# A change to a kernel

A Trainium2 kernel in raw Bass for eight cores. Each change is traced through the code before it is run; then its result is given, and at the end why.

## The inputs

From the reference program:

~~~python
kernel_name = 'mk_sandwich_d1_jaxref_1024_f8de48'
def setup_inputs(seed: int = 0):
    np.random.seed(seed)
    _w = jnp.asarray
    def _L0_attn_setup():
        import math
        import jax, jax.numpy as jnp
        import numpy as np
        NUM_HEAD = 16
        BLOCK_SIZE = 2048
        def get_slopes(n):
            def pow2(n):
                start = 2 ** (-2 ** (-(math.log2(n) - 3)))
                return [start * start ** i for i in range(n)]
            if math.log2(n).is_integer():
                return pow2(n)
            c = 2 ** math.floor(math.log2(n))
            return pow2(c) + get_slopes(2 * c)[0::2][:n - c]
        key = jax.random.key(seed)
        ks = jax.random.split(key, 5)
        B, T, C = (4, 2048, 1024)
        x = jax.random.normal(ks[0], (B, T, C), dtype=jnp.float32)
        Wq = 0.02 * jax.random.normal(ks[1], (C, C), dtype=jnp.float32)
        Wk = 0.02 * jax.random.normal(ks[2], (C, C), dtype=jnp.float32)
        Wv = 0.02 * jax.random.normal(ks[3], (C, C), dtype=jnp.float32)
        Wo = 0.02 * jax.random.normal(ks[4], (C, C), dtype=jnp.float32)
        return {'x': x, 'Wq': Wq, 'Wk': Wk, 'Wv': Wv, 'Wo': Wo}
    _L0_attn_in = _L0_attn_setup()
    def _L0_ffn_setup():
        import jax, jax.numpy as jnp
        import numpy as np
        E = 8
        TOP_K = 2
        LN_EPS = 1e-05
        def _layernorm(x, g, b):
            mu = jnp.mean(x, axis=-1, keepdims=True)
            var = jnp.var(x, axis=-1, keepdims=True)
            return (x - mu) * jax.lax.rsqrt(var + LN_EPS) * g + b
        key = jax.random.key(seed)
        ks = jax.random.split(key, 4)
        B, T, H, HF = (4, 2048, 1024, 2048)
        s_in = 1.0 / np.sqrt(H)
        s_hid = 1.0 / np.sqrt(HF)
        return {'x': jax.random.normal(ks[0], (B, T, H), dtype=jnp.float32), 'ln_g': jnp.ones((H,), dtype=jnp.float32), 'ln_b': jnp.zeros((H,), dtype=jnp.float32), 'rW': jax.random.normal(ks[1], (H, E), dtype=jnp.float32) * s_in, 'rb': jnp.zeros((E,), dtype=jnp.float32), 'W1': jax.random.normal(ks[2], (E, H, HF), dtype=jnp.float32) * s_in, 'b1': jnp.zeros((E, HF), dtype=jnp.float32), 'W2': jax.random.normal(ks[3], (E, HF, H), dtype=jnp.float32) * s_hid, 'b2': jnp.zeros((E, H), dtype=jnp.float32)}
    _L0_ffn_in = _L0_ffn_setup()
    _d = {
        "L0_attn_x": _L0_attn_in["x"],
        "L0_attn_Wq": _L0_attn_in["Wq"],
        "L0_attn_Wk": _L0_attn_in["Wk"],
        "L0_attn_Wv": _L0_attn_in["Wv"],
        "L0_attn_Wo": _L0_attn_in["Wo"],
        "L0_ffn_ln_g": _L0_ffn_in["ln_g"],
        "L0_ffn_ln_b": _L0_ffn_in["ln_b"],
        "L0_ffn_rW": _L0_ffn_in["rW"],
        "L0_ffn_rb": _L0_ffn_in["rb"],
        "L0_ffn_W1": _L0_ffn_in["W1"],
        "L0_ffn_b1": _L0_ffn_in["b1"],
        "L0_ffn_W2": _L0_ffn_in["W2"],
        "L0_ffn_b2": _L0_ffn_in["b2"],
    }
    _x0 = _d["L0_attn_x"]
    _d["L0_attn_x"] = jax.random.normal(jax.random.fold_in(jax.random.key(seed), 1), (8, 2048, 1024), dtype=_x0.dtype)
    del _x0
    return _d
~~~

## The kernel

This version passes the check below. Parts that the changes do not touch are left out, as marked.

~~~python
import math
import contextlib
import numpy as np
import concourse.bass as bass
import concourse.mybir as mybir
from concourse.bass_utils import run_bass_kernel_spmd
F32 = mybir.dt.float32
BF16 = mybir.dt.bfloat16
I32 = mybir.dt.int32
AF = mybir.ActivationFunctionType
ALU = mybir.AluOpType
AX = mybir.AxisListType.X
C = 1024
NH = 16
E = 8
HF = 2048
EPS = 1e-5
T = 2048
NC4 = 4
NPL = 23
BSZ = 256
TABR = 7 * 2048 + NPL * BSZ
SPARE = 256
KB = 1024
GRP = []
# ... lines 26 to 30 left out
NST = _f
NIT = NST + 2
NG = len(GRP)
STEP = [(g, kb) for g in range(NG) for kb in range(GRP[g][3])]
SUBW = [128, 256] + [512] * 6
PLN = 3
def _slopes(n):
    start = 2 ** (-(2 ** (-(math.log2(n) - 3))))
    return [start * start ** i for i in range(n)]
def _mask_counts():
    cnt, n = {}, 0
    for s, (g, kb) in enumerate(STEP):
        if kb >= 4 * GRP[g][0]:
            n += 1
            cnt[s] = n
    return cnt
class Plan:
    def __init__(self):
# ... lines 49 to 59 left out
        for g in range(NG):
# ... lines 61 to 73 left out
            for j, it in enumerate(its):
# ... lines 75 to 78 left out
                for (k, i, npart) in mine:
# ... lines 80 to 82 left out
                    if i == npart - 1:
                        self.end[it].append(self.num[k])
                        if k[0] == "O" and k[2] == 1:
                            o = k[1]
                            for nm, dl in (("sa", 1), ("r1", 3), ("x1", 4), ("sx", 5), ("r2", 7), ("u", 8), ("z", 9)):
                                self.pos[nm].setdefault(it + dl, []).append(o)
                            due.append([it + 11, ("Z", o)])
                        if k[0] == "X" and k[1] >= 5:
                            t = k[1]
                            for nm, dl in (("lns", -5), ("lnr", -3), ("lnz", -2)):
                                self.pos[nm].setdefault(max(it + dl, 0), []).append(t)
        assert not due, due
    def add(self, k):
        self.num[k] = len(self.unit)
        self.unit.append(k)
    def whole(self, it, k):
        self.add(k)
        npart = 4 if k[0] in "QKVO" else 1
        for i in range(npart):
            self.at[it].append((self.num[k], i, npart))
        self.end[it].append(self.num[k])
    def special(self, it, due):
        for d in sorted(due):
            if d[0] <= it:
                due.remove(d)
                kind, o = d[1]
                self.whole(it, d[1])
                if kind == "Z":
                    due.append([it + 3, ("R", o)])
                if kind == "R":
                    self.pos["e2"].setdefault(it + 2, []).append(o)
                    due.append([it + 3, ("P", o)])
                return
    def spread(self, c, p):
        o0 = 4 * (c - 1)
        t0 = 4 * (c + 1)
        if c == 0:
            return {0: [("V", t, 1) for t in range(4)] + [("X", 4)], 1: [("X", 5), ("V", 4, 0)],
                    2: [("X", 6), ("V", 4, 1)], 3: [("X", 7), ("V", 5, 0)], 4: [("V", 5, 1), ("V", 6, 0)],
                    5: [("V", 6, 1)], 6: [("V", 7, 0)], 7: [("V", 7, 1)]}[p]
        if c < 3:
            return {0: [("X", t0)],
                    1: [("X", t0 + 1), ("O", o0, 0), ("O", o0, 1)],
                    2: [("X", t0 + 2), ("V", t0, 0), ("V", t0, 1)],
# ... lines 127 to 131 left out
        if p in (1, 2, 4, 5):
            i = {1: 0, 2: 1, 4: 2, 5: 3}[p]
            return [("O", o0 + i, 0), ("O", o0 + i, 1)]
        return []
def build_core_program():
    nc = bass.Bass("TRN2", target_bir_lowering=False)
    def din(name, shape, dt):
        return nc.dram_tensor(name, shape, dt, kind="ExternalInput").ap()
    def dscr(name, shape, dt):
        return nc.dram_tensor(name, shape, dt, kind="Internal").ap()
# ... lines 142 to 156 left out
    y_out = nc.dram_tensor("y", [T, C], F32, kind="ExternalOutput").ap()
# ... lines 158 to 163 left out
    U = pl.unit
    N = pl.num
    MK = _mask_counts()
    slope = _slopes(NH)
    BLK = [p // 2 + (12 if p % 2 else 0) for p in range(NPL)]
    es = contextlib.ExitStack()
    with es:
        arena = es.enter_context(nc.sbuf_tensor("arena", [128, 208 * KB - 256], mybir.dt.uint8))
        base = nc.lookup_mloc(arena).addr
        def vt(name, shape, dt, off):
            return nc.alloc_sbuf_tensor_at(name, shape, dt, offset=base + off)
        WQ = vt("WQ", [128, 8192], BF16, 0)
        WK = vt("WK", [128, 8192], BF16, 16 * KB)
        WV = vt("WV", [128, 8192], BF16, 32 * KB)
        z1T = [vt("z1Ta", [128, 4096], BF16, 48 * KB), vt("z1Tb", [128, 4096], BF16, 56 * KB)]
        kT = vt("kT", [128, 16384], BF16, 64 * KB)
        VS = vt("VS", [128, 16384], BF16, 96 * KB)
        FS = vt("FS", [128, 1024], BF16, 128 * KB)
        WO = vt("WO", [128, 8192], BF16, 132 * KB)
# ... lines 183 to 193 left out
        CB = 204 * KB
# ... lines 195 to 213 left out
        tzT = [vt("tzT%d" % i, [128, 1024], BF16, (104 + 2 * i) * KB) for i in range(4)]
        tst = vt("tst", [128, 128], F32, 112 * KB)
        trs = vt("trs", [128, 512], F32, 113 * KB)
        tpos = vt("tpos", [128, 8], I32, 115 * KB)
        tdat = vt("tdat", [128, 16], F32, 115 * KB + 64)
        xsc = vt("xsc", [128, 1024], F32, 116 * KB)
        W1s = [vt("W1a", [128, 16384], BF16, 0), vt("W1b", [128, 16384], BF16, 64 * KB)]
        W2s = [vt("W2a", [128, 16384], BF16, 32 * KB), vt("W2b", [128, 16384], BF16, 96 * KB)]
        yb = [vt("yb%d" % i, [128, 2048], F32, (132 + 8 * i) * KB) for i in range(2)]
        hT = vt("hT", [128, 4096], BF16, 148 * KB)
        b2s = [vt("b2a", [128, 1024], F32, 156 * KB), vt("b2b", [128, 1024], F32, 160 * KB)]
        zg = [vt("zg%d" % i, [128, 2048], BF16, (164 + 4 * i) * KB) for i in range(3)]
        zT = [vt("zTa", [128, 2048], BF16, 176 * KB), vt("zTb", [128, 2048], BF16, 180 * KB)]
        b1s = [vt("b1s%d" % i, [128, 16], F32, 186 * KB + 64 * i) for i in range(3)]
        lst = [vt("lst%d" % i, [128, 4], F32, 187 * KB + 32 * i) for i in range(6)]
        toki = [vt("toki%d" % i, [128, 2], I32, 188 * KB + 32 * i) for i in range(6)]
        idx = vt("idx", [128, 7 * NPL], I32, 189 * KB)
        fst = vt("fst", [128, 16 * 20], F32, 190 * KB)
        x1f = vt("x1f", [128, 16384], F32, 64 * KB)
        accf = vt("accf", [128, 16384], F32, 0)
        ident = bfc[:, 0:128]
        ones = bfc[:, 128:256]
        cmask = bfc[:, 256:384]
        rev = cst[:, 0:8]
        kcst = cst[:, 8:16]
        bidx = cst[:, 16:16 + NPL]
        pcol = cst[:, 40:41]
        gcol = cst[:, 41:49]
        bcol = cst[:, 49:57]
        rbrow = cst[:, 57:65]
        tokf = cst[:, 65:81]
        PB = [es.enter_context(nc.psum_tensor("pb%d" % i, [128, 512], F32)) for i in range(8)]
        def pbf(i):
            return PB[i][:, :].bitcast(BF16)
        def ap(t, off, dims):
            a = t if isinstance(t, bass.AP) else t[:, :]
            return bass.AP(tensor=a.tensor, offset=a.offset + off, ap=[a.ap[0]] + dims)
        def sem(name):
            return es.enter_context(nc.semaphore(name))
        s_c, s_c2, s_small = sem("s_c"), sem("s_c2"), sem("s_small")
        s_init = sem("s_init")
        s_xh = [sem("s_xh%d" % i) for i in range(4)]
        s_x, s_st, s_rq, s_z1 = sem("s_x"), sem("s_st"), sem("s_rq"), sem("s_z1")
        s_wq, s_wk = [sem("s_wq%d" % i) for i in range(8)], [sem("s_wk%d" % i) for i in range(8)]
        s_wv, s_wo = [sem("s_wv0"), sem("s_wv1")], sem("s_wo")
        s_fu = sem("s_fu")
        s_f = [sem("s_f0"), sem("s_f1")]
        s_sc, s_ex, s_mk, s_pv = sem("s_sc"), sem("s_ex"), sem("s_mk"), sem("s_pv")
        s_dn, s_nm, s_rc, s_at = sem("s_dn"), sem("s_nm"), sem("s_rc"), sem("s_at")
        s_sa, s_r1, s_x1, s_sx, s_r2, s_u, s_z = (sem("s_sa"), sem("s_r1"), sem("s_x1"), sem("s_sx"), sem("s_r2"),
                                                  sem("s_u"), sem("s_z"))
        s_x0, s_x1s, s_us, s_zs = sem("s_x0"), sem("s_x1s"), sem("s_us"), sem("s_zs")
        s_m, s_d, s_e2, s_ps = sem("s_m"), sem("s_d"), sem("s_e2"), sem("s_ps")
        s_tab, s_ttab = [sem("s_tab0"), sem("s_tab1")], sem("s_ttab")
        s_dd = sem("s_dd")
        s_tx0 = [sem("s_tx0%d" % i) for i in range(4)]
        s_to, s_tsa, s_ta, s_tx, s_tsx, s_tr2, s_tu, s_tz_ = (sem("s_to"), sem("s_tsa"), sem("s_ta"), sem("s_tx"),
                                                             sem("s_tsx"), sem("s_tr2"), sem("s_tu"), sem("s_tz"))
        s_tzt, s_tze, s_trt, s_tlg, s_tm, s_td, s_te2, s_tp, s_tps = (
            sem("s_tzt"), sem("s_tze"), sem("s_trt"), sem("s_tlg"), sem("s_tm"), sem("s_td"), sem("s_te2"),
            sem("s_tp"), sem("s_tps"))
        s_idx = sem("s_idx")
        s_wf = [[sem("s_wf%d_%d" % (h, q)) for q in range(8)] for h in range(2)]
        s_ls = [sem("s_ls%d" % i) for i in range(6)]
        s_li = sem("s_li")
        s_zg = [sem("s_zg%d" % i) for i in range(3)]
        s_b1 = [sem("s_b1%d" % i) for i in range(3)]
        s_b2 = [sem("s_b20"), sem("s_b21")]
        s_t, s_te, s_h, s_ge, s_m2, s_ye, s_y, s_ad = (sem("s_t"), sem("s_te"), sem("s_h"), sem("s_ge"), sem("s_m2"),
                                                       sem("s_ye"), sem("s_y"), sem("s_ad"))
        s_x1l = [sem("s_x1l%d" % i) for i in range(4)]
        s_al = [sem("s_al%d" % i) for i in range(8)]
        s_fs, s_fr, s_fo, s_yo = sem("s_fs"), sem("s_fr"), sem("s_fo"), sem("s_yo")
        def evacuated(e, n):
            e.wait_ge(s_f[n % 2], n // 2 + 1)
        def off0(s):
            g, kb = STEP[s]
            return max(0, kb - 4 * GRP[g][0]) * 128
        block = es.enter_context(nc.Block())
        @block.sync
        def _(e):
            e.dma_start(out=xh[0][:, :], in_=x_in[0:128, :]).then_inc(s_xh[0], 16)
            e.dma_start(out=cst[:, :], in_=cst_in).then_inc(s_c, 16)
            e.dma_start(out=bfc[:, :], in_=bfc_in).then_inc(s_c, 16)
            for t in range(1, 4):
                e.dma_start(out=xh[t][:, :], in_=x_in[t * 128:(t + 1) * 128, :]).then_inc(s_xh[t], 16)
            e.dma_start(out=FS[:, :], in_=f_in).then_inc(s_c2, 16)
            e.dma_start(out=rwf[:, :], in_=rw_in).then_inc(s_c2, 16)
            e.dma_start(out=xr[:, :], in_=x_in[512:640, :]).then_inc(s_x, 16)
            e.dma_start(out=tab, in_=tab0_in).then_inc(s_dd, 16)
            e.dma_start(out=zd[T:T + SPARE, :], in_=z0_in).then_inc(s_dd, 16)
            e.dma_start(out=accd[T:T + SPARE, :], in_=x_in[0:SPARE, :]).then_inc(s_dd, 16)
            for it in range(NIT + 6):
                for t in pl.pos["lns"].get(it + 4, []) if it else \
                        [t for k in range(5) for t in pl.pos["lns"].get(k, [])]:
                    e.wait_ge(s_z1, t)
                    e.dma_start(out=xr[:, :], in_=x_in[t * 128:(t + 1) * 128, :]).then_inc(s_x, 16)
                for o in pl.pos["sa"].get(it, []):
                    if o >= 2:
                        e.wait_ge(s_x1s, 16 * (o - 1))
                        e.wait_ge(s_u, o - 1)
                    e.dma_start(out=xt_[o % 2][:, :], in_=x_in[o * 128:(o + 1) * 128, :]).then_inc(s_x0, 16)
                for o in pl.pos["x1"].get(it - 1, []):
                    e.wait_ge(s_x1, o + 1)
                    e.dma_start(out=x1d[o * 128:(o + 1) * 128, :], in_=xt_[o % 2][:, :]).then_inc(s_x1s, 16)
                    e.wait_ge(s_x1s, 16 * (o + 1))
                for o in pl.pos["z"].get(it - 1, []):
                    e.wait_ge(s_u, o + 1)
                    e.dma_start(out=accd[o * 128:(o + 1) * 128, :], in_=at_[o % 2][:, :]).then_inc(s_us, 16)
                    e.wait_ge(s_z, o + 1)
                    e.dma_start(out=zd[o * 128:(o + 1) * 128, :], in_=zt[:, :]).then_inc(s_zs, 16)
                    e.wait_ge(s_us, 16 * (o + 1))
                    e.wait_ge(s_zs, 16 * (o + 1))
            e.wait_ge(s_sc, 2 * NST)
            for i in range(4):
                e.dma_start(out=tx[i][:, :], in_=x_in[(12 + i) * 128:(13 + i) * 128, :]).then_inc(s_tx0[i], 16)
            for i in range(4):
                o = 12 + i
                e.wait_ge(s_tx, i + 1)
                e.dma_start(out=x1d[o * 128:(o + 1) * 128, :], in_=tx[i][:, :]).then_inc(s_x1s, 16)
                e.wait_ge(s_tz_, i + 1)
                e.dma_start(out=zd[o * 128:(o + 1) * 128, :], in_=tz[i][:, :]).then_inc(s_zs, 16)
                e.wait_ge(s_tu, i + 1)
                e.dma_start(out=accd[o * 128:(o + 1) * 128, :], in_=ta[i][:, :]).then_inc(s_us, 16)
            e.wait_ge(s_x1s, 16 * 16)
            e.wait_ge(s_m2, 16 * 22)
            for k in range(4):
                e.dma_start(out=x1f[:, k * 4096:(k + 1) * 4096].rearrange("p (t c) -> p t c", t=4),
                            in_=x1d[k * 512:(k + 1) * 512, :].rearrange("(t p) c -> p t c", p=128)
                            ).then_inc(s_x1l[k], 16)
            e.wait_ge(s_m2, 16 * 23)
            e.wait_ge(s_ad, 32 * NPL)
            for k in range(8):
                e.dma_start(out=accf[:, k * 2048:(k + 1) * 2048].rearrange("p (t c) -> p t c", t=2),
                            in_=accd[k * 256:(k + 1) * 256, :].rearrange("(t p) c -> p t c", p=128)
                            ).then_inc(s_al[k], 16)
            for t in range(16):
                e.wait_ge(s_fo, t + 1)
                e.dma_start(out=y_out[t * 128:(t + 1) * 128, :], in_=accf[:, t * 1024:(t + 1) * 1024]
                            ).then_inc(s_yo, 16)
            e.wait_ge(s_yo, 16 * 16)
        @block.gpsimd
        def _(e):
            def wqk(dc):
                e.dma_start(out=WQ[:, dc * 1024:(dc + 1) * 1024], in_=wq_in[:, dc, :]).then_inc(s_wq[dc], 16)
                e.dma_start(out=WK[:, dc * 1024:(dc + 1) * 1024], in_=wk_in[:, dc, :]).then_inc(s_wk[dc], 16)
            last_w = e.to_reg(E * 512 - 1)
            last_b2 = e.to_reg(E - 1)
            wqk(0)
            for half in range(2):
                e.dma_start(out=WV[:, :].rearrange("p (cc d) -> p cc d", cc=8)[:, :, half * 512:(half + 1) * 512],
# ... lines 365 to 386 left out
            for q in range(4):
                e.dma_start(out=W1s[0][:, q * 4096:(q + 1) * 4096], in_=w1_in[q * 128:(q + 1) * 128, :]
                            ).then_inc(s_wf[0][q], 16)
            for q in range(4):
# ... lines 391 to 398 left out
            def list_gather(p):
                e.indirect_dma_start(out=lst[p % 6][:, :], out_offset=None, in_=tab4,
                                     in_offset=bass.IndirectOffsetOnAxis(idx[:, p:p + 1], 0)).then_inc(s_ls[p % 6], 16)
            def z_gather(p):
                e.wait_ge(s_li, p + 1)
                if p >= 3:
                    e.wait_ge(s_t, 2 * (p - 2))
                for i in range(2):
                    e.indirect_dma_start(out=zg[p % 3][:, i * 1024:(i + 1) * 1024], out_offset=None, in_=zd,
                                         in_offset=bass.IndirectOffsetOnAxis(toki[p % 6][:, i:i + 1], 0)).then_inc(s_zg[p % 3], 16)
            def b1_gather(p):
                if p >= 3:
                    e.wait_ge(s_ge, 16 * (p - 2))
                e.indirect_dma_start(out=b1s[p % 3][:, :], out_offset=None, in_=b1_in,
                                     in_offset=bass.IndirectOffsetOnAxis(idx[:, 6 * NPL + p:6 * NPL + p + 1], 0)).then_inc(s_b1[p % 3], 16)
            def b2_gather(p):
                if p >= 2:
                    e.wait_ge(s_y, p - 1)
                e.indirect_dma_start(out=b2s[p % 2][:, :], out_offset=None, in_=b2_in,
                                     in_offset=bass.IndirectOffsetOnAxis(idx[:, 5 * NPL + p:5 * NPL + p + 1], 0),
                                     bounds_check=last_b2, oob_is_err=False).then_inc(s_b2[p % 2], 16)
            def w_gather(p, q):
# ... lines 421 to 427 left out
                col = (1 + q % 4) * NPL + p
                dst = W1s[h] if q < 4 else W2s[h]
                e.indirect_dma_start(out=dst[:, (q % 4) * 4096:(q % 4 + 1) * 4096], out_offset=None, in_=src,
                                     in_offset=bass.IndirectOffsetOnAxis(idx[:, col:col + 1], 0),
                                     bounds_check=last_w, oob_is_err=False).then_inc(s_wf[h][q], 16)
            def y_scatter(p):
                e.wait_ge(s_y, p + 1)
                if p >= 1:
                    e.wait_ge(s_ad, 32 * p)
                for i in range(2):
                    e.indirect_dma_start(out=accd, out_offset=bass.IndirectOffsetOnAxis(toki[p % 6][:, i:i + 1], 0),
                                         in_=yb[p % 2][:, i * 1024:(i + 1) * 1024], in_offset=None,
                                         compute_op=ALU.add).then_inc(s_ad, 16)
# ... lines 441 to 474 left out
        def _(e):
            def unit_part(n, i, npart):
# ... lines 477 to 488 left out
                elif kind in "QK":
                    c, dc = k[1], k[2]
                    W = WQ if kind == "Q" else WK
# ... lines 492 to 495 left out
                    for cc in range(lo, hi):
                        r = e.matmul(PB[bk][:, :], W[:, dc * 1024 + cc * 128:dc * 1024 + cc * 128 + 128],
                                     z1T[c % 2][:, cc * 512:(cc + 1) * 512], start=(cc == 0), stop=(cc == 7))
                elif kind == "V":
                    t, half = k[1], k[2]
                    c, j = t // 4, t % 4
# ... lines 502 to 504 left out
                    for cc in range(lo, hi):
                        r = e.matmul(PB[bk][:, :], z1T[c % 2][:, cc * 512 + j * 128:cc * 512 + j * 128 + 128],
                                     WV[:, cc * 1024 + half * 512:cc * 1024 + half * 512 + 512],
                                     start=(cc == 0), stop=(cc == 7))
                elif kind == "O":
                    o, half = k[1], k[2]
                    c, j = o // 4, o % 4
# ... lines 512 to 514 left out
                    for cc in range(lo, hi):
                        r = e.matmul(PB[bk][:, :], aT[c % 2][:, cc * 512 + j * 128:cc * 512 + j * 128 + 128],
                                     WO[:, cc * 1024 + half * 512:cc * 1024 + half * 512 + 512],
                                     start=(cc == 0), stop=(cc == 7))
                elif kind == "Z":
                    o = k[1]
                    e.wait_ge(s_z, o + 1)
                    for cc in range(8):
                        r = e.transpose(pbf(bk)[:, cc * 128:(cc + 1) * 128], zt[:, cc * 128:(cc + 1) * 128], ident)
                elif kind == "R":
                    o = k[1]
                    evacuated(e, N[("Z", o)])
                    for cc in range(8):
                        r = e.matmul(PB[bk][:, 0:8], zTr[:, cc * 128:(cc + 1) * 128], rwg[:, cc * 8:cc * 8 + 8],
                                     start=(cc == 0), stop=(cc == 7))
                elif kind == "P":
                    o = k[1]
                    e.wait_ge(s_m, o + 1)
                    e.matmul(PB[bk][:, 0:8], cmask, mcur[:, 0:8], start=True, stop=False)
                    r = e.matmul(PB[bk][:, 0:8], ones, mrun[:, :], start=False, stop=True)
                elif kind == "C":
                    e.wait_ge(s_init, 1)
                    for cc in range(8):
# ... lines 538 to 555 left out
            def weighted(s):
                g, kb = STEP[s]
                c, p, f, kn = GRP[g]
                q0 = off0(s)
                if kb == 0 and g >= 1:
                    e.wait_ge(s_dn, g)
                    e.wait_ge(s_nm, g)
                if g == 0:
                    evacuated(e, N[("V", kb, 0)])
                if kb == 0 and c == 0 and p == 4:
                    for t in range(4):
                        evacuated(e, N[("V", t, 1)])
                if kb == 0 and c >= 1 and p == 0:
                    for t in range(4 * c, 4 * c + 4):
                        evacuated(e, N[("V", t, 0)])
# ... lines 571 to 589 left out
            for it in range(NIT):
                if it < NST:
                    scores(it)
                for (n, i, npart) in pl.at[it]:
                    unit_part(n, i, npart)
                if it >= 2:
                    weighted(it - 2)
            nfu = len(U)
            tbk = [(0, 1), (2, 3), (6, 7), (4, 5)]
            def out_part(i, lo, hi):
                for cc in range(lo, hi):
                    for half in range(2):
                        r = e.matmul(PB[tbk[i][half]][:, :], aT[1][:, cc * 512 + i * 128:cc * 512 + i * 128 + 128],
                                     WO[:, cc * 1024 + half * 512:cc * 1024 + half * 512 + 512],
                                     start=(cc == 0), stop=(cc == 7))
                return r
            e.wait_ge(s_ex, 2 * NST)
            e.wait_ge(s_at, 31)
            out_part(0, 0, 7)
            out_part(1, 0, 7)
            e.wait_ge(s_at, 32)
            out_part(0, 7, 8).then_inc(s_to, 1)
            out_part(1, 7, 8).then_inc(s_to, 1)
            evacuated(e, nfu - 2)
            evacuated(e, nfu - 1)
            out_part(2, 0, 8).then_inc(s_to, 1)
            e.wait_ge(s_dn, 32)
            e.wait_ge(s_nm, 32)
            out_part(3, 0, 8).then_inc(s_to, 1)
            for i in range(4):
                e.wait_ge(s_tz_, i + 1)
                e.wait_ge(s_ta, i + 1)
                for cc in range(8):
                    r = e.transpose(pbf(tbk[i][0])[:, cc * 128:(cc + 1) * 128], tz[i][:, cc * 128:(cc + 1) * 128], ident)
                r.then_inc(s_tzt, 1)
                if i >= 1:
                    e.wait_ge(s_tze, i)
                    for cc in range(8):
                        r = e.matmul(PB[1][:, (i - 1) * 8:i * 8], tzT[i - 1][:, cc * 128:(cc + 1) * 128],
                                     rwg[:, cc * 8:cc * 8 + 8], start=(cc == 0), stop=(cc == 7))
                    r.then_inc(s_trt, 1)
            e.wait_ge(s_tze, 4)
            for cc in range(8):
                r = e.matmul(PB[1][:, 24:32], tzT[3][:, cc * 128:(cc + 1) * 128],
                             rwg[:, cc * 8:cc * 8 + 8], start=(cc == 0), stop=(cc == 7))
            r.then_inc(s_trt, 1)
            e.wait_ge(s_tm, 1)
            for j in range(4):
                e.matmul(PB[3][:, 32:40], ones, mcur[:, j * 8:j * 8 + 8], start=(j == 0), stop=False)
            e.matmul(PB[3][:, 32:40], ones, mrun[:, :], start=False, stop=True).then_inc(s_tp, 1)
            for i in range(4):
                e.matmul(PB[3][:, i * 8:i * 8 + 8], ones, mrun[:, :], start=True, stop=False)
                for j in range(i):
                    e.matmul(PB[3][:, i * 8:i * 8 + 8], ones, mcur[:, j * 8:j * 8 + 8], start=False, stop=False)
                r = e.matmul(PB[3][:, i * 8:i * 8 + 8], cmask, mcur[:, i * 8:i * 8 + 8], start=False, stop=True)
            r.then_inc(s_tp, 1)
            def turn(p):
                e.wait_ge(s_zg[p % 3], 32 * (p // 3 + 1))
                for k in range(2):
                    if p >= 1:
                        e.wait_ge(s_te, 2 * (p - 1) + k + 1)
                    for j in range(4):
                        for i in range(2):
                            cc = 4 * k + j
                            r = e.transpose(pbf(6 + k)[:, j * 256 + i * 128:j * 256 + i * 128 + 128],
                                            zg[p % 3][:, i * 1024 + cc * 128:i * 1024 + cc * 128 + 128], ident)
                    r.then_inc(s_t, 1)
            e.wait_ge(s_tps, 1)
            turn(0)
            for p in range(NPL):
                h = p % 2
                e.wait_ge(s_te, 2 * (p + 1))
                for fc in range(16):
                    if fc % 4 == 0:
                        e.wait_ge(s_wf[h][fc // 4], 16 * (p // 2 + 1))
                    if 16 * p + fc >= 2:
                        e.wait_ge(s_ge, 16 * p + fc - 1)
                    for cc in range(8):
                        w0 = (fc // 4) * 4096 + cc * 512 + (fc % 4) * 128
                        r = e.matmul(PB[4 + fc % 2][:, 0:256], W1s[h][:, w0:w0 + 128],
                                     zT[h][:, cc * 256:(cc + 1) * 256], start=(cc == 0), stop=(cc == 7))
                    r.then_inc(s_h, 1)
                if p + 1 < NPL:
                    turn(p + 1)
                if p >= 1:
                    e.wait_ge(s_ye, 4 * p)
                for fc in range(16):
                    e.wait_ge(s_ge, 16 * p + fc + 1)
                    if fc % 4 == 0:
                        e.wait_ge(s_wf[h][4 + fc // 4], 16 * (p // 2 + 1))
                    for i in range(2):
                        for hs in range(2):
                            r = e.matmul(PB[2 * i + hs][:, :], hT[:, fc * 256 + i * 128:fc * 256 + i * 128 + 128],
                                         W2s[h][:, fc * 1024 + hs * 512:fc * 1024 + hs * 512 + 512],
                                         start=(fc == 0), stop=(fc == 15))
                    r.then_inc(s_m2, 1)
        @block.scalar
        def _(e):
            def rs(st, v, o):
                e.activation(st[:, o:o + 1], st[:, v:v + 1], AF.Ln, bias=epsv[:, 0:1], scale=1.0)
                e.drain()
                return e.activation(st[:, o + 1:o + 2], st[:, o:o + 1], AF.Exp, bias=0.0, scale=-0.5)
            def rs2(st, v, o):
                e.activation(st[:, o:o + 1], st[:, v:v + 1], AF.Ln, bias=epsv[:, 0:1], scale=1.0)
                e.drain()
                e.activation(st[:, o + 1:o + 2], st[:, o:o + 1], AF.Exp, bias=0.0, scale=-0.5)
                e.activation(st[:, o + 2:o + 3], st[:, o:o + 1], AF.Exp, bias=0.0, scale=-1.0)
                e.drain()
                e.activation(st[:, o + 3:o + 4], st[:, o + 2:o + 3], AF.Ln, bias=epsv[:, 1:2], scale=-EPS)
                e.drain()
                return e.activation(st[:, o + 4:o + 5], st[:, o + 3:o + 4], AF.Exp, bias=0.0, scale=-0.5)
            def ln_r(t):
                sp = st1[:, (t % 2) * 16:(t % 2) * 16 + 16]
                e.wait_ge(s_st, t + 1)
                rs(sp, 13, 14).then_inc(s_rq, 1)
            e.wait_ge(s_init, 1)
            for t in range(5):
                ln_r(t)
            for it in range(NIT + 20):
                if it < NST:
                    g, kb = STEP[it]
                    c, p, f, kn = GRP[g]
                    q0 = off0(it)
                    w = SUBW[p]
                    for hp in range(2):
                        h = 2 * p + hp
                        e.wait_ge(s_sc, 2 * it + hp + 1)
                        if it >= 4:
                            e.wait_ge(s_pv, it - 3)
                        for sb in range(q0 // w, 512 // w):
                            a0, a1 = max(q0, sb * w), (sb + 1) * w
                            bias = slope[h] * (128.0 * kb + 64.0 - (512.0 * c + sb * w + w / 2))
                            r = e.activation(slab[it % 4][:, hp * 512 + a0:hp * 512 + a1],
                                             PB[2 * (it % 2) + hp][:, a0:a1], AF.Exp, bias=float(bias), scale=0.125)
                        r.then_inc(s_ex, 1)
                for g in range(NG):
                    c, p, f, kn = GRP[g]
                    if f + kn + 1 == it:
                        e.wait_ge(s_pv, f + kn)
                        if g >= 1:
                            e.wait_ge(s_at, g)
                        fn = AF.Copy if p < PLN else AF.Ln
                        e.activation(den[:, :], PB[5][:, :], fn).then_inc(s_dn, 1)
                        if p >= PLN:
                            e.drain()
                            e.activation(den[:, :], den[:, :], AF.Exp, bias=0.0, scale=-1.0).then_inc(s_rc, 1)
                for n in pl.end[it] if it < NIT else []:
                    if U[n][0] == "O":
                        o, half = U[n][1], U[n][2]
                        e.wait_ge(s_fu, n + 1)
                        if o >= 2 and half == 0:
                            e.wait_ge(s_us, 16 * (o - 1))
                            e.wait_ge(s_z, o - 1)
                        e.copy(at_[o % 2][:, half * 512:(half + 1) * 512], PB[6 + n % 2][:, :]
                               ).then_inc(s_f[n % 2], 1)
                for t in pl.pos["lnr"].get(it, []):
                    ln_r(t)
                for o in pl.pos["r1"].get(it, []):
                    e.wait_ge(s_sa, o + 1)
                    rs(stO[:, (o % 2) * 32:(o % 2) * 32 + 32], 13, 14).then_inc(s_r1, 1)
                for o in pl.pos["r2"].get(it, []):
                    e.wait_ge(s_sx, o + 1)
                    rs2(stO[:, (o % 2) * 32:(o % 2) * 32 + 32], 17, 18).then_inc(s_r2, 1)
                for o in pl.pos["e2"].get(it, []):
                    e.wait_ge(s_d, o + 1)
                    e.activation(rsc[:, 61:62], rsc[:, 60:61], AF.Exp, bias=0.0, scale=1.0).then_inc(s_e2, 1)
            tbk = [(0, 1), (2, 3), (6, 7), (4, 5)]
            def norm_in(i):
                st = tst[:, i * 32:i * 32 + 32]
                e.wait_ge(s_tsa, i + 1)
                rs(st, 13, 14)
                e.activation(st[:, 24:25], st[:, 12:13], AF.Copy, bias=0.0, scale=-1.0)
                e.drain()
                e.activation(st[:, 25:26], st[:, 24:25], AF.Copy, bias=0.0, scale=st[:, 15:16])
                e.drain()
                for half in range(2):
                    r = e.activation(ta[i][:, half * 512:(half + 1) * 512], PB[tbk[i][half]][:, :], AF.Identity,
                                     bias=st[:, 25:26], scale=st[:, 15:16])
                r.then_inc(s_ta, 1)
            def second(i):
                st = tst[:, i * 32:i * 32 + 32]
                e.wait_ge(s_tsx, i + 1)
                rs2(st, 17, 18).then_inc(s_tr2, 1)
            def evac_z(i):
                e.wait_ge(s_tzt, i + 1)
                e.copy(tzT[i][:, :], pbf(tbk[i][0])).then_inc(s_tze, 1)
            for j in range(7):
                if 0 <= j - 2 < 4:
                    evac_z(j - 2) if j - 2 < 0 else None
                if j < 4:
                    norm_in(j)
                if 0 <= j - 1 < 4:
                    second(j - 1)
                if 0 <= j - 2 < 4:
                    evac_z(j - 2)
            e.wait_ge(s_td, 1)
            e.activation(trs[:, 244:248], trs[:, 240:244], AF.Exp, bias=0.0, scale=1.0).then_inc(s_te2, 1)
            for p in range(NPL):
                e.wait_ge(s_b1[p % 3], 16 * (p // 3 + 1))
                if p >= 1:
                    e.wait_ge(s_m2, 16 * p)
                for fc in range(16):
                    e.wait_ge(s_h, 16 * p + fc + 1)
                    e.activation(hT[:, fc * 256:(fc + 1) * 256], PB[4 + fc % 2][:, 0:256], AF.Gelu,
                                 bias=b1s[p % 3][:, fc:fc + 1], scale=1.0).then_inc(s_ge, 1)
            for t in range(16):
                st = fst[:, t * 20:t * 20 + 20]
                e.wait_ge(s_fs, t + 1)
                rs(st, 13, 14)
                e.activation(st[:, 16:17], st[:, 12:13], AF.Copy, bias=0.0, scale=-1.0)
                e.drain()
                e.activation(st[:, 17:18], st[:, 16:17], AF.Copy, bias=0.0, scale=st[:, 15:16])
                e.drain()
                e.activation(accf[:, t * 1024:(t + 1) * 1024], accf[:, t * 1024:(t + 1) * 1024], AF.Identity,
                             bias=st[:, 17:18], scale=st[:, 15:16]).then_inc(s_fr, 1)
        @block.vector
        def _(e):
            def stats(st, so, do, b0, b1):
                e.bn_stats(st[:, so:so + 6], b0)
                e.bn_stats(st[:, so + 6:so + 12], b1)
                e.drain()
                return e.bn_aggr(st[:, do:do + 2], st[:, so:so + 12])
            def halves(b):
                return b[:, 0:512], b[:, 512:1024]
            def ln_s(t):
                sp = st1[:, (t % 2) * 16:(t % 2) * 16 + 16]
                xb = xh[t] if t < 4 else xr
                if t < 4:
                    e.wait_ge(s_xh[t], 16)
                else:
                    e.wait_ge(s_x, 16 * (t - 3))
                if t >= 2:
                    e.wait_ge(s_z1, t - 1)
                stats(sp, 0, 12, *halves(xb)).then_inc(s_st, 1)
            def ln_z(t):
                sp = st1[:, (t % 2) * 16:(t % 2) * 16 + 16]
                xb = xh[t] if t < 4 else xr
                zb = z1h[t] if t < 5 else z1s
                e.wait_ge(s_rq, t + 1)
                if t >= 6:
                    e.wait_ge(s_fu, N[("X", t - 1)] + 1)
                e.tensor_scalar(zb[:, :], xb[:, :], sp[:, 12:13], sp[:, 15:16], ALU.subtract, ALU.mult
                                ).then_inc(s_z1, 1)
            def top2(q, nt, logits, bc_rb, rel):
                def b3(off):
                    return ap(q, off, [[8, nt], [1, 8]])
                def col(off):
                    return ap(q, off, [[1, nt]])
                def spread(off):
                    return ap(q, off, [[1, nt], [0, 8]])
                rv = ap(rev, 0, [[0, nt], [1, 8]])
                s = 48 * nt
                e.tensor_tensor(b3(0), logits, bc_rb, ALU.add).then_inc(rel, 1)
                e.drain()
                e.reduce_max(col(s), b3(0), axis=AX)
                e.drain()
                e.tensor_tensor(b3(8 * nt), b3(0), spread(s), ALU.is_equal)
                e.drain()
                e.tensor_tensor(b3(8 * nt), b3(8 * nt), rv, ALU.mult)
                e.drain()
                e.reduce_max(col(s + 2 * nt), b3(8 * nt), axis=AX)
                e.drain()
                e.tensor_tensor(b3(16 * nt), rv, spread(s + 2 * nt), ALU.is_equal)
                e.drain()
                e.scalar_tensor_tensor(b3(0), b3(16 * nt), -1e30, b3(0), ALU.mult, ALU.add)
                e.drain()
                e.reduce_max(col(s + nt), b3(0), axis=AX)
                e.drain()
                e.tensor_tensor(b3(8 * nt), b3(0), spread(s + nt), ALU.is_equal)
                e.drain()
                e.tensor_tensor(b3(8 * nt), b3(8 * nt), rv, ALU.mult)
                e.drain()
                e.reduce_max(col(s + 3 * nt), b3(8 * nt), axis=AX)
                e.drain()
                e.tensor_tensor(b3(24 * nt), rv, spread(s + 3 * nt), ALU.is_equal)
                e.drain()
            def picks(q, nt, tok, dt_):
                s = 48 * nt
                e.tensor_scalar(ap(q, s + 14 * nt, [[1, nt]]), ap(q, s + 13 * nt, [[1, nt]]), 1.0, None, ALU.add)
                e.drain()
                e.reciprocal(ap(q, s + 15 * nt, [[1, nt]]), ap(q, s + 14 * nt, [[1, nt]]))
                e.drain()
                e.tensor_copy(ap(dt_, 1, [[4, nt]]), ap(q, s + 15 * nt, [[1, nt]]))
                e.tensor_tensor(ap(dt_, 3, [[4, nt]]), ap(q, s + 15 * nt, [[1, nt]]), ap(q, s + 13 * nt, [[1, nt]]),
                                ALU.mult)
                e.tensor_copy(ap(dt_, 0, [[4, nt], [2, 2]]), ap(tok, 0, [[1, nt], [0, 2]]))
            def rows(q, nt, ranks, rel, pos):
                s = 48 * nt
                for k in range(2):
                    r = e.tensor_tensor(ap(q, (32 + 8 * k) * nt, [[8, nt], [1, 8]]), ranks,
                                        ap(q, (16 + 8 * k) * nt, [[8, nt], [1, 8]]), ALU.mult)
                if rel is not None:
                    r.then_inc(rel, 1)
                e.drain()
                e.reduce_sum(ap(q, s + 6 * nt, [[1, 2 * nt]]), ap(q, 32 * nt, [[8, 2 * nt], [1, 8]]), axis=AX)
                e.drain()
                return e.tensor_tensor(pos, ap(q, s + 6 * nt, [[1, 2 * nt]]), ap(q, s + 8 * nt, [[1, 2 * nt]]), ALU.add)
            def evac(n):
                k = U[n]
# ... lines 889 to 891 left out
                if kind == "X":
                    t = k[1]
                    c, j = t // 4, t % 4
                    e.tensor_copy(ap(z1T[c % 2], j * 128, [[512, 8], [1, 128]]),
                                  pbf(bk).rearrange("p (cc t) -> p cc t", cc=8)).then_inc(s_f[n % 2], 1)
                elif kind == "Q":
                    c, dc = k[1], k[2]
                    e.tensor_copy(qT[(8 * c + dc) % 2][:, :], PB[bk][:, :]).then_inc(s_f[n % 2], 1)
                elif kind == "K":
                    c, dc = k[1], k[2]
                    e.tensor_copy(kT[:, dc * 2048 + c * 512:dc * 2048 + c * 512 + 512], PB[bk][:, :]
                                  ).then_inc(s_f[n % 2], 1)
                elif kind == "V":
                    t, half = k[1], k[2]
                    if n < pl.nhead:
                        e.wait_ge(s_c2, 32)
                    e.tensor_tensor(VS[:, t * 1024 + half * 512:t * 1024 + half * 512 + 512],
                                    PB[bk][:, :], FS[:, half * 512:half * 512 + 512], ALU.mult
                                    ).then_inc(s_f[n % 2], 1)
                elif kind == "C":
                    e.tensor_tensor(rbc[:, :], PB[bk][:, 0:8], rbrow, ALU.add).then_inc(s_f[n % 2], 1)
                elif kind == "Z":
                    e.tensor_copy(zTr[:, :], pbf(bk)).then_inc(s_f[n % 2], 1)
                elif kind == "R":
                    o = k[1]
                    top2(rsc, 1, ap(PB[bk], 0, [[8, 1], [1, 8]]), ap(rbc, 0, [[8, 1], [1, 8]]), s_f[n % 2])
                    e.tensor_tensor(rsc[:, 60:61], rsc[:, 49:50], rsc[:, 48:49], ALU.subtract).then_inc(s_d, 1)
                    e.tensor_scalar(rsc[:, 56:58], rsc[:, 50:52], -2048.0, 16383.0, ALU.mult, ALU.add)
                    e.tensor_tensor(mcur[:, 0:8], rsc[:, 16:24], rsc[:, 24:32], ALU.add).then_inc(s_m, 1)
                elif kind == "P":
                    o = k[1]
                    e.wait_ge(s_e2, o + 1)
# ... lines 924 to 950 left out
            for it in range(NIT + 20):
# ... lines 952 to 998 left out
                for g in range(NG):
                    c, p, f, kn = GRP[g]
                    if f + kn + 2 == it:
                        if p == 0 and c >= 2:
                            e.wait_ge(s_fu, N[("O", 4 * (c - 2) + 3, 1)] + 1)
                        if p < PLN:
# ... lines 1005 to 1013 left out
            def t_stats(i):
                e.wait_ge(s_to, i + 1)
                stats(tst[:, i * 32:i * 32 + 32], 0, 12, PB[tbk[i][0]][:, :], PB[tbk[i][1]][:, :]).then_inc(s_tsa, 1)
            def t_x1(i):
                st = tst[:, i * 32:i * 32 + 32]
                e.wait_ge(s_ta, i + 1)
                e.wait_ge(s_tx0[i], 16)
                e.tensor_tensor(tx[i][:, :], ta[i][:, :], tx[i][:, :], ALU.add).then_inc(s_tx, 1)
                e.drain()
                stats(st, 0, 16, *halves(tx[i])).then_inc(s_tsx, 1)
            def t_z(i):
                st = tst[:, i * 32:i * 32 + 32]
                e.wait_ge(s_tr2, i + 1)
                e.tensor_scalar(ta[i][:, :], tx[i][:, :], st[:, 16:17], st[:, 19:20], ALU.subtract, ALU.mult
                                ).then_inc(s_tu, 1)
                e.drain()
                e.tensor_scalar(tz[i][:, :], ta[i][:, :], st[:, 22:23], None, ALU.mult).then_inc(s_tz_, 1)
# ... lines 1031 to 1095 left out
            def tokens(p):
                e.wait_ge(s_ls[p % 6], 16 * (p // 6 + 1))
                if p >= 6:
                    e.wait_ge(s_ad, 32 * (p - 5))
                e.tensor_copy(toki[p % 6][:, :], ap(lst[p % 6], 0, [[2, 2]])).then_inc(s_li, 1)
            def turned(p):
                for k in range(2):
                    e.wait_ge(s_t, 2 * p + k + 1)
                    for j in range(4):
                        cc = 4 * k + j
                        r = e.tensor_scalar(zT[p % 2][:, cc * 256:(cc + 1) * 256], pbf(6 + k)[:, j * 256:(j + 1) * 256],
                                            gcol[:, cc:cc + 1], bcol[:, cc:cc + 1], ALU.mult, ALU.add)
                    r.then_inc(s_te, 1)
# ... lines 1109 to 1111 left out
            for p in range(NPL):
# ... lines 1113 to 1118 left out
                for i in range(2):
                    for hs in range(2):
                        y0 = i * 1024 + hs * 512
                        e.tensor_tensor(yb[p % 2][:, y0:y0 + 512], PB[2 * i + hs][:, :],
                                        b2s[p % 2][:, hs * 512:(hs + 1) * 512], ALU.add).then_inc(s_ye, 1)
                e.drain()
                for i in range(2):
# ... lines 1126 to 1130 left out
            for t in range(16):
# ... lines 1132 to 1135 left out
                for t2 in ([t - 1] if 1 <= t < 15 else [14, 15] if t == 15 else []):
# ... lines 1137 to 1139 left out
                    e.tensor_tensor(accf[:, t2 * 1024:(t2 + 1) * 1024], accf[:, t2 * 1024:(t2 + 1) * 1024],
                                    x1f[:, t2 * 1024:(t2 + 1) * 1024], ALU.add).then_inc(s_fo, 1)
    return nc
def _host_consts():
    import ml_dtypes
    BF = ml_dtypes.bfloat16
# ... lines 1146 to 1160 left out
    tab0[:, 0] = T + np.arange(TABR) % SPARE
    return fac, bfc.astype(BF), cst, tab0, np.zeros((SPARE, C), BF)
def kernel(L0_attn_x, L0_attn_Wq, L0_attn_Wk, L0_attn_Wv, L0_attn_Wo,
           L0_ffn_ln_g, L0_ffn_ln_b, L0_ffn_rW, L0_ffn_rb, L0_ffn_W1,
           L0_ffn_b1, L0_ffn_W2, L0_ffn_b2):
    x = np.ascontiguousarray(np.asarray(L0_attn_x, dtype=np.float32))
    def f32(a):
        return np.asarray(a, np.float32)
    def by_col(w):
        return np.ascontiguousarray(f32(w).reshape(8, 128, 8, 128).transpose(1, 2, 0, 3).reshape(128, 8, 1024))
    def by_row(w):
        return np.ascontiguousarray(f32(w).reshape(8, 128, 1024).transpose(1, 0, 2))
    fac, bfc, cst, tab0, z0 = _host_consts()
    cst[:, 41:49] = f32(L0_ffn_ln_g).reshape(8, 128).T
# ... lines 1175 to 1189 left out
    res = run_bass_kernel_spmd(nc, in_maps, core_ids=list(range(8)))
    return np.stack([np.asarray(res.results[c]["y"]) for c in range(8)], axis=0)
~~~

## The check

Each version is built for the chip and then run in the instruction-level simulator with its race detector on. The run must end, and the outputs must be finite and agree with the reference within bounds. A version can fail by a data race, a semaphore race, a deadlock, NaN or inf, wrong values, a read of memory that it has not written, or a refusal by the build. The simulator fills memory that was never written with NaN and refuses most reads of bytes that still belong to an earlier tile.

## Change 1, to the kernel above

~~~diff
--- before.py
+++ after.py
@@ -286,6 +286,8 @@
         s_fs, s_fr, s_fo, s_yo = sem("s_fs"), sem("s_fr"), sem("s_fo"), sem("s_yo")
         def evacuated(e, n):
             e.wait_ge(s_f[n % 2], n // 2 + 1)
+        def hslot(fc):
+            return 256 * (fc // 2 % 2)
         def off0(s):
             g, kb = STEP[s]
             return max(0, kb - 4 * GRP[g][0]) * 128
@@ -662,11 +664,11 @@
                 for fc in range(16):
                     if fc % 4 == 0:
                         e.wait_ge(s_wf[h][fc // 4], 16 * (p // 2 + 1))
-                    if 16 * p + fc >= 2:
-                        e.wait_ge(s_ge, 16 * p + fc - 1)
+                    if 16 * p + fc >= 4:
+                        e.wait_ge(s_ge, 16 * p + fc - 3)
                     for cc in range(8):
                         w0 = (fc // 4) * 4096 + cc * 512 + (fc % 4) * 128
-                        r = e.matmul(PB[4 + fc % 2][:, 0:256], W1s[h][:, w0:w0 + 128],
+                        r = e.matmul(PB[4 + fc % 2][:, hslot(fc):hslot(fc) + 256], W1s[h][:, w0:w0 + 128],
                                      zT[h][:, cc * 256:(cc + 1) * 256], start=(cc == 0), stop=(cc == 7))
                     r.then_inc(s_h, 1)
                 if p + 1 < NPL:
@@ -790,7 +792,7 @@
                     e.wait_ge(s_m2, 16 * p)
                 for fc in range(16):
                     e.wait_ge(s_h, 16 * p + fc + 1)
-                    e.activation(hT[:, fc * 256:(fc + 1) * 256], PB[4 + fc % 2][:, 0:256], AF.Gelu,
+                    e.activation(hT[:, fc * 256:(fc + 1) * 256], PB[4 + fc % 2][:, hslot(fc):hslot(fc) + 256], AF.Gelu,
                                  bias=b1s[p % 3][:, fc:fc + 1], scale=1.0).then_inc(s_ge, 1)
             for t in range(16):
                 st = fst[:, t * 20:t * 20 + 20]
~~~

### Trace

1. The diff, hunk by hunk.
 - Hunk 1 adds `hslot(fc)`, which returns `256 * (fc // 2 % 2)`, that is 0 or 256.
 - Hunk 2, tensor queue: the wait before the first-layer matmuls goes from `s_ge >= 16p+fc-1` (from index 2) to `s_ge >= 16p+fc-3` (from index 4). The output moves from columns 0:256 to `hslot(fc):hslot(fc)+256` of `PB[4 + fc % 2]`.
 - Hunk 3, scalar queue: the Gelu reads the same moved columns. `hT`, `s_h` and `s_ge` keep their indices.

2. Shapes and legality. `PB[i]` is [128, 512] F32, 2 KiB per partition, one bank. Columns 256:512 end at byte 2048, inside the bank. The matmul output is 256 fp32 wide and the Gelu reads 256 fp32 into 256 bf16. `hslot` is defined in the enclosing function before the blocks, so both queues see it. No space grows.

3. Slot map, with n = 16p + fc. fc 0: bank 4, columns 0:256. fc 1: bank 5, 0:256. fc 2: bank 4, 256:512. fc 3: bank 5, 256:512. fc 4: bank 4, 0:256 again. Since 16 is a multiple of 4, the map continues across p: fc 0 of the next p reuses the slot of fc 12. Reuse distance is 4.

4. Are the bytes free at reuse? At n = 4 the wait is `s_ge >= 1`, so Gelu 0 is done, and it read the same columns. At p = 1, fc = 0, n = 16 the wait is `s_ge >= 13`, so Gelu 12 is done, same slot. At p = 22, fc = 15, n = 367 the wait is `s_ge >= 364`, so Gelu 363 (fc 11) is done: bank 5, 256:512, the same slot. Byte by byte the reuse is ordered.

5. Is the bank free as well? At n = 2 no `s_ge` wait remains. The tensor queue issues the group for fc 2 into bank 4, columns 256:512, right after fc 1. Meanwhile the scalar queue passes `e.wait_ge(s_h, 1)` and reads bank 4, columns 0:256, for fc 0. What orders Gelu 0 against matmul group 2? Group 2 waits on `s_wf[0][0]` at fc 0 only and has no wait at fc 2. Gelu 0 waits for `s_h >= 1`, which fires at the end of group 0. Neither waits for the other. Both cover all 128 partitions, hence every quadrant of bank 4.

6. The Trainium skill's PSUM page states that a TensorE write and a ScalarE read on one bank and quadrant at once raise `PSUM_COLLISION`, even at disjoint columns, and that guarding must be by bank. Before the change, group 2 waited for `s_ge >= 1`, which is exactly Gelu 0 complete, so bank 4 had one user at a time. Now group n may run with Gelu n-2 pending in the same bank.

7. Does timing separate them? By the skill's figures a Gelu with a pointer bias on 256 columns costs about 280 + 213 ns, near 490 ns. A group of eight 256-column matmuls takes about 8 × 109, near 870 ns warm. Gelu 0 starts when group 0 ends, while group 1 runs in bank 5. If the Gelu keeps pace it is finished before group 2 starts. Thus the overlap need not occur in time at fc 2. At p = 0, Gelu 0 also waits on `s_b1[0]` and on the scalar queue's earlier work; for p >= 1, Gelu 16p waits on `s_m2 >= 16p`, whose matmuls sit earlier on the tensor queue, so that one is soon met. A detector that judges by ordering rather than by time still finds Gelu n-2 and group n unordered in one bank; one judging bytes alone would not.

8. Accumulation bits. Group 2's `start=True` clears the written bits of the whole of bank 4 over all four quadrants, columns 0:256 included. Was a group open there? Group 0 closed with cc = 7, and TensorE completes matmuls in program order. Only bits are cleared; the data of group 0 stays readable. Group 4 starts with its own `start`. Values therefore stay right.

9. Second-layer and neighbour uses. The second layer writes banks 0 to 3, and `turn` writes banks 6 and 7, so neither touches 4 or 5. The `hT` overwrite in p+1 still waits `s_m2 >= 16(p+1)`. At p = 0, fc 0 and 1 had no `s_ge` wait before either; fc 2 and 3 now enter columns 256:512 of banks 4 and 5. Earlier tail readers of those banks are norm_in(3) and `t_stats(3)`, which precede `s_tps` through the routing chain, so the whole banks are free. Second-layer matmuls wait `s_ge >= 16p+fc+1`, so `hT` is full before use.

10. Semaphores. Each wait is lower than before on the same single-producer counter, so no cycle can appear and no count becomes ambiguous.

11. Weighing: bytes, bits, values and liveness hold. What remains is a tensor write and a scalar read of one bank, all quadrants, with no ordering edge, met first between group 2 and Gelu 0 and recurring at every n >= 2. The forecast is a PSUM bank conflict reported as a data race; doubt remains over whether the detector counts disjoint columns of a bank.

Verdict before the run: it fails with a data race (chance of passing: 22 in 100).

### Result

The version failed with a data race.

~~~text
PsumBankConflict: PSUM bank conflict (core 0): Activation READ(pb4) and the earlier PE WRITE(pb4) both use PSUM bank 4, partitions 0-31, and nothing orders them: the earlier instruction is PE instruction #3419 and engine Activation is only synchronized with PE instructions through #3403.
Prior Instruction I-6849 :  PE Matmult out=[dt.float32@pb4_set+256:[[512, 128], [1, 256]]] in=[dt.bfloat16@zTa_126_set+1792:[[2048, 128], [1, 256]], dt.bfloat16@W1a_114_set+3840:[[16384, 128], [1, 128]]] start_tensor_calc=False stop_tensor_calc=True tile_size=(128, 128) tile_position=(0, 0)  update:S[s_h]++1
Current Instruction I-15325 : ACT Activation out=[dt.bfloat16@hT_120_set:[[4096, 128], [1, 256]]] in=[dt.float32@pb4_set:[[512, 128], [1, 256]], dt.float32@b1s0_128_set:[[16, 128], [1, 1]], 1, 0] func=ActivationFunctionType.Gelu  update:S[s_ge]++1
~~~

## Trying a fix

Step 5 found this. W1a+3840 with zTa+1792 is fc 2, cc 7, PE #3419; Activation's Gelu 0 is synchronized through #3403, sixteen matmuls earlier, the end of group 0. Four groups need four banks: PB[6] and PB[7] are idle there, provided turn waits for their Gelus.

~~~diff
--- before.py
+++ after.py
@@ -287,6 +287,6 @@
         def evacuated(e, n):
             e.wait_ge(s_f[n % 2], n // 2 + 1)
-        def hslot(fc):
-            return 256 * (fc // 2 % 2)
+        def hbank(fc):
+            return 4 + fc % 4
         def off0(s):
             g, kb = STEP[s]
@@ -651,4 +651,5 @@
                     if p >= 1:
                         e.wait_ge(s_te, 2 * (p - 1) + k + 1)
+                        e.wait_ge(s_ge, 16 * p - 1 + k)
                     for j in range(4):
                         for i in range(2):
@@ -669,5 +670,5 @@
                     for cc in range(8):
                         w0 = (fc // 4) * 4096 + cc * 512 + (fc % 4) * 128
-                        r = e.matmul(PB[4 + fc % 2][:, hslot(fc):hslot(fc) + 256], W1s[h][:, w0:w0 + 128],
+                        r = e.matmul(PB[hbank(fc)][:, 0:256], W1s[h][:, w0:w0 + 128],
                                      zT[h][:, cc * 256:(cc + 1) * 256], start=(cc == 0), stop=(cc == 7))
                     r.then_inc(s_h, 1)
@@ -793,5 +794,5 @@
                 for fc in range(16):
                     e.wait_ge(s_h, 16 * p + fc + 1)
-                    e.activation(hT[:, fc * 256:(fc + 1) * 256], PB[4 + fc % 2][:, hslot(fc):hslot(fc) + 256], AF.Gelu,
+                    e.activation(hT[:, fc * 256:(fc + 1) * 256], PB[hbank(fc)][:, 0:256], AF.Gelu,
                                  bias=b1s[p % 3][:, fc:fc + 1], scale=1.0).then_inc(s_ge, 1)
             for t in range(16):
~~~

Each bank returns after four groups, and s_ge >= 16p+fc-3 covers its previous Gelu. s_te >= 2(p+1) frees banks 6 and 7 before the first layer; turn(p) then waits for Gelus 14 and 15 of p-1, counts 16p-1 and 16p. Their matmuls are already issued, so no cycle shows. The risk is a left-out use of banks 6 and 7, which seems small. Chance of passing: 93 in 100.

The patched version passed the check.

The run confirms that one bank per group in flight removes the conflict; it was not run on a chip. The patch cures the fault and keeps `s_ge >= 16p+fc-3`. It gives up the packing into columns 256:512, and the freedom of `turn(p)` to write bank 6 before Gelu 14 of p-1 is done and bank 7 before Gelu 15 is done. Restoring `s_ge >= 16 * p + fc - 1` at the reuse wait would also mend it, but would take back the lookahead.

## Why change 1 failed

Engines must be kept apart in PSUM by bank and quadrant, even at disjoint columns; the skill's PSUM page gives this rule. Before the change `s_ge >= 16 * p + fc - 1` completed the previous Gelu in that bank before the next group wrote there. On a chip the skill states a collision gives wrong reads and status 1004 when the accesses overlap in time; whether they do here is not run.

The trace in hindsight. The forecast was right, and steps 5 and 6 decided it. Steps 7 and 11 left open whether disjoint columns count; the result settles that they do. The timing estimate of step 7 held only if the Gelu keeps pace, and a late start of the Gelu could still give overlap. Two statements are false, and neither changes the verdict. Step 9 names only `norm_in(3)` and `t_stats(3)` as the tail readers of banks 4 and 5, but `evac_z(3)` also reads bank 4. Its conclusion that the banks are free holds on printed lines: the tensor queue waits for `s_ta >= 4`, which follows `t_stats(3)` through `s_tsa`, and for `s_tze >= 4` before the first layer. Step 11 says that the missing order recurs "at every n >= 2", and steps 6 and 7 say the same of group n in general. For fc 0 and 1 at p >= 1 it does not recur: the second layer of p-1 has already waited on the tensor queue for `s_ge >= 16 * p`, so Gelu n-2 is done. The fault recurs only for fc 2 to 15. The patched version uses banks 4 to 7 in turn, so there Gelu n-2 and group n lie in different banks.

To carry over. When a change packs two buffers into one PSUM bank and loosens the reuse wait to match, check the wait per bank and quadrant: any two accesses by different engines to the same bank and quadrant must be ordered, whichever columns they touch.
